# Reordering the per-tile context prefetch on the sync queue in the cross-attention phase

A Trainium2 kernel in raw Bass, reviewed for correctness before it was run.

## The reference

~~~python
import numpy as np
import jax
import jax.numpy as jnp
def _softmax(x, axis=-1):
    return jax.nn.softmax(x, axis=axis)
def _gelu(x):
    return jax.nn.gelu(x, approximate=True)
def _silu(x):
    return jax.nn.silu(x)
def _sigmoid(x):
    return jax.nn.sigmoid(x)
def _layernorm(x, axis=-1, eps=1e-05):
    m = jnp.mean(x, axis=axis, keepdims=True)
    v = jnp.var(x, axis=axis, keepdims=True)
    return (x - m) / jnp.sqrt(v + eps)
def _scatter_add(tgt, idx, src, axis=0):
    return tgt.at[idx].add(src)
def _segment_sum(src, seg, n):
    return jax.ops.segment_sum(src, seg, n)
kernel_name = 'mk_perceiver_d1_seqx_r2_71a59c'
def setup_inputs(seed: int=0):
    np.random.seed(seed)
    _w = jnp.asarray
    def _rec_inputs():
        import jax
        import jax.numpy as jnp
        _rk = jax.random.key(seed)
        x = -0.000125 + 0.9999 * jax.random.normal(jax.random.fold_in(_rk, 1), (16, 64, 1024), jnp.float32)
        _lenS = 64 - jax.random.randint(jax.random.fold_in(_rk, 7), (16,), 0, max(1, 64 // 4) + 1, jnp.int32)
        _lenS2 = 1601 - jax.random.randint(jax.random.fold_in(_rk, 8), (16,), 0, max(1, 1601 // 4) + 1, jnp.int32)
        _ctx_2048P = jax.random.normal(jax.random.fold_in(_rk, 11), (16, 16, 1024), jnp.float32)
        _ctx_2048c = jax.random.dirichlet(jax.random.fold_in(_rk, 511), 0.3 * jnp.ones((16,), jnp.float32), (16, 1601))
        _ctx_2048t = jnp.einsum('bsk,bkd->bsd', _ctx_2048c, _ctx_2048P)
        _ctx_2048t = _ctx_2048t * jax.lax.rsqrt(jnp.mean(jnp.square(_ctx_2048t)) + 1e-12) * 0.953939
        ctx_2048 = -1.52775e-05 + 0.999936 * (_ctx_2048t + 0.3 * jax.random.normal(jax.random.fold_in(_rk, 611), (16, 1601, 1024), jnp.float32))
        return (x, ctx_2048)
    x, ctx_2048 = _rec_inputs()
    def _L0_xattn_setup():
        import jax, jax.numpy as jnp
        import numpy as np
        BN_EPS = 1e-05
        RENORM_EPS = 1e-09
        B, C, M, N = (128, 64, 64, 1024)
        key = jax.random.key(seed)
        k1, k2, k3, k4, k5 = jax.random.split(key, 5)
        x1 = jax.random.normal(k1, (B, C, N), dtype=jnp.float32)
        x2 = jax.random.normal(k2, (B, M, N), dtype=jnp.float32)
        x1_2 = jax.random.normal(k3, (B, M, N), dtype=jnp.float32)
        conv_w = jax.random.normal(k4, (C, C), dtype=jnp.float32) * (1.0 / np.sqrt(C))
        conv_b = jax.random.normal(k5, (C,), dtype=jnp.float32) * 0.01
        bn_gamma = jnp.ones((C,), dtype=jnp.float32)
        bn_beta = jnp.zeros((C,), dtype=jnp.float32)
        return {'x1': x1, 'x2': x2, 'x1_2': x1_2, 'conv_w': conv_w, 'conv_b': conv_b, 'bn_gamma': bn_gamma, 'bn_beta': bn_beta}
    _L0_xattn_all = _L0_xattn_setup()
    _L0_xattn_in = {k: v for k, v in _L0_xattn_all.items() if k in ('conv_w', 'conv_b', 'bn_gamma', 'bn_beta')}
    del _L0_xattn_all
    def _L0_attn_setup():
        import math
        import jax, jax.numpy as jnp
        import numpy as np
        B, T, E = (2, 1024, 1024)
        NUM_HEADS = 16
        H = NUM_HEADS // 2
        D = E // NUM_HEADS
        DEPTH = 12
        LAMBDA_INIT = 0.8 - 0.6 * math.exp(-0.3 * DEPTH)
        EPS = 1e-05
        def _forward(x, Wq, Wk, Wv, Wo, lq1, lk1, lq2, lk2, g):
            Bz, Tl, _ = x.shape
            q = (x @ Wq).reshape(Bz, Tl, H, 2, D)
            k = (x @ Wk).reshape(Bz, Tl, H, 2, D)
            v = (x @ Wv).reshape(Bz, Tl, H, 2 * D)
            scale = D ** (-0.5)
            causal = jnp.tril(jnp.ones((Tl, Tl), dtype=bool))
            def attend(qc, kc):
                s = jnp.einsum('bthd,bshd->bhts', qc, kc) * scale
                s = jnp.where(causal, s, -jnp.inf)
                a = jax.nn.softmax(s, axis=-1)
                return jnp.einsum('bhts,bshe->bthe', a, v)
            o1 = attend(q[..., 0, :], k[..., 0, :])
            o2 = attend(q[..., 1, :], k[..., 1, :])
            lam = jnp.exp(jnp.sum(lq1 * lk1)) - jnp.exp(jnp.sum(lq2 * lk2)) + LAMBDA_INIT
            o = o1 - lam * o2
            o = o * jax.lax.rsqrt(jnp.mean(o * o, axis=-1, keepdims=True) + EPS) * g
            o = o * (1.0 - LAMBDA_INIT)
            return o.reshape(Bz, Tl, E) @ Wo
        key = jax.random.key(seed)
        ks = jax.random.split(key, 10)
        sc = lambda k, shape, std: jax.random.normal(k, shape, dtype=jnp.float32) * std
        return {'x': jax.random.normal(ks[0], (B, T, E), dtype=jnp.float32), 'Wq': sc(ks[1], (E, E), 0.02), 'Wk': sc(ks[2], (E, E), 0.02), 'Wv': sc(ks[3], (E, E), 0.02), 'Wo': sc(ks[4], (E, E), 0.02), 'lambda_q1': sc(ks[5], (D,), 0.1), 'lambda_k1': sc(ks[6], (D,), 0.1), 'lambda_q2': sc(ks[7], (D,), 0.1), 'lambda_k2': sc(ks[8], (D,), 0.1), 'g': jnp.ones((2 * D,), dtype=jnp.float32)}
    _L0_attn_all = _L0_attn_setup()
    _L0_attn_in = {k: v for k, v in _L0_attn_all.items() if k in ('Wq', 'Wk', 'Wv', 'Wo', 'lambda_q1', 'lambda_k1', 'lambda_q2', 'lambda_k2', 'g')}
    del _L0_attn_all
    def _L0_ffn_setup():
        import jax, jax.numpy as jnp
        import numpy as np
        THRESHOLD = 0.05
        ACT_BITS = 4
        QMAX = 2 ** (ACT_BITS - 1) - 1
        EPS = 1e-08
        def ternarize(W, threshold):
            absW = jnp.abs(W)
            delta = threshold * jnp.max(absW)
            mask = absW > delta
            n = jnp.maximum(jnp.sum(mask), 1)
            alpha = jnp.sum(jnp.where(mask, absW, 0.0)) / n
            Wt = alpha * jnp.sign(W) * mask
            return W + jax.lax.stop_gradient(Wt - W)
        def ternary_linear(x, W, b, threshold=THRESHOLD):
            Wq = ternarize(W, threshold)
            return jnp.einsum('bsd,hd->bsh', x, Wq) + b
        def fp4_activation(x):
            scale = jnp.max(jnp.abs(x)) / QMAX + EPS
            q = jnp.clip(jnp.round(x / scale), -QMAX, QMAX) * scale
            return x + jax.lax.stop_gradient(q - x)
        key = jax.random.key(seed)
        k1, k2, k3, k4, k5 = jax.random.split(key, 5)
        B, S, D, H = (2, 2048, 1024, 4096)
        x = jax.random.normal(k1, (B, S, D), dtype=jnp.float32)
        W1 = jax.random.normal(k2, (H, D), dtype=jnp.float32) * (1.0 / np.sqrt(D))
        b1 = jax.random.normal(k3, (H,), dtype=jnp.float32) * 0.02
        W2 = jax.random.normal(k4, (D, H), dtype=jnp.float32) * (1.0 / np.sqrt(H))
        b2 = jax.random.normal(k5, (D,), dtype=jnp.float32) * 0.02
        return {'x': x, 'W1': W1, 'b1': b1, 'W2': W2, 'b2': b2}
    _L0_ffn_all = _L0_ffn_setup()
    _L0_ffn_in = {k: v for k, v in _L0_ffn_all.items() if k in ('W1', 'b1', 'W2', 'b2')}
    del _L0_ffn_all
    return {'x': x, 'ctx_2048': ctx_2048, 'L0_xattn_conv_w': _L0_xattn_in['conv_w'], 'L0_xattn_conv_b': _L0_xattn_in['conv_b'], 'L0_xattn_bn_gamma': _L0_xattn_in['bn_gamma'], 'L0_xattn_bn_beta': _L0_xattn_in['bn_beta'], 'L0_attn_Wq': _L0_attn_in['Wq'], 'L0_attn_Wk': _L0_attn_in['Wk'], 'L0_attn_Wv': _L0_attn_in['Wv'], 'L0_attn_Wo': _L0_attn_in['Wo'], 'L0_attn_lambda_q1': _L0_attn_in['lambda_q1'], 'L0_attn_lambda_k1': _L0_attn_in['lambda_k1'], 'L0_attn_lambda_q2': _L0_attn_in['lambda_q2'], 'L0_attn_lambda_k2': _L0_attn_in['lambda_k2'], 'L0_attn_g': _L0_attn_in['g'], 'L0_ffn_W1': _L0_ffn_in['W1'], 'L0_ffn_b1': _L0_ffn_in['b1'], 'L0_ffn_W2': _L0_ffn_in['W2'], 'L0_ffn_b2': _L0_ffn_in['b2']}
def reference(x, ctx_2048, L0_xattn_conv_w, L0_xattn_conv_b, L0_xattn_bn_gamma, L0_xattn_bn_beta, L0_attn_Wq, L0_attn_Wk, L0_attn_Wv, L0_attn_Wo, L0_attn_lambda_q1, L0_attn_lambda_k1, L0_attn_lambda_q2, L0_attn_lambda_k2, L0_attn_g, L0_ffn_W1, L0_ffn_b1, L0_ffn_W2, L0_ffn_b2):
    import jax
    import jax.numpy as jnp
    def _L0_xattn_ref(x1, x2, x1_2, conv_w, conv_b, bn_gamma, bn_beta):
        import jax, jax.numpy as jnp
        import numpy as np
        BN_EPS = 1e-05
        RENORM_EPS = 1e-09
        B, C, M, N = (128, 64, 64, 1024)
        energy = jnp.einsum('bcn,bmn->bcm', x1, x2)
        attn = jax.nn.softmax(energy, axis=-1)
        attn = attn / (RENORM_EPS + attn.sum(axis=1, keepdims=True))
        x_r = jnp.einsum('bcm,bmn->bcn', attn, x1_2)
        t = x1 - (jnp.einsum('oc,bcn->bon', conv_w, x_r) + conv_b[None, :, None])
        mean = t.mean(axis=(0, 2), keepdims=True)
        var = t.var(axis=(0, 2), keepdims=True)
        t_hat = (t - mean) * jax.lax.rsqrt(var + BN_EPS)
        t_bn = t_hat * bn_gamma[None, :, None] + bn_beta[None, :, None]
        x_r_out = jax.nn.relu(t_bn)
        return x1 + x_r_out
    def _L0_attn_ref(x, Wq, Wk, Wv, Wo, lambda_q1, lambda_k1, lambda_q2, lambda_k2, g):
        import math
        import jax, jax.numpy as jnp
        import numpy as np
        B, T, E = (2, 1024, 1024)
        NUM_HEADS = 16
        H = NUM_HEADS // 2
        D = E // NUM_HEADS
        DEPTH = 12
        LAMBDA_INIT = 0.8 - 0.6 * math.exp(-0.3 * DEPTH)
        EPS = 1e-05
        def _forward(x, Wq, Wk, Wv, Wo, lq1, lk1, lq2, lk2, g):
            Bz, Tl, _ = x.shape
            q = (x @ Wq).reshape(Bz, Tl, H, 2, D)
            k = (x @ Wk).reshape(Bz, Tl, H, 2, D)
            v = (x @ Wv).reshape(Bz, Tl, H, 2 * D)
            scale = D ** (-0.5)
            causal = jnp.tril(jnp.ones((Tl, Tl), dtype=bool))
            def attend(qc, kc):
                s = jnp.einsum('bthd,bshd->bhts', qc, kc) * scale
                s = jnp.where(causal, s, -jnp.inf)
                a = jax.nn.softmax(s, axis=-1)
                return jnp.einsum('bhts,bshe->bthe', a, v)
            o1 = attend(q[..., 0, :], k[..., 0, :])
            o2 = attend(q[..., 1, :], k[..., 1, :])
            lam = jnp.exp(jnp.sum(lq1 * lk1)) - jnp.exp(jnp.sum(lq2 * lk2)) + LAMBDA_INIT
            o = o1 - lam * o2
            o = o * jax.lax.rsqrt(jnp.mean(o * o, axis=-1, keepdims=True) + EPS) * g
            o = o * (1.0 - LAMBDA_INIT)
            return o.reshape(Bz, Tl, E) @ Wo
        return _forward(x, Wq, Wk, Wv, Wo, lambda_q1, lambda_k1, lambda_q2, lambda_k2, g)
    def _L0_ffn_ref(x, W1, b1, W2, b2):
        import jax, jax.numpy as jnp
        import numpy as np
        THRESHOLD = 0.05
        ACT_BITS = 4
        QMAX = 2 ** (ACT_BITS - 1) - 1
        EPS = 1e-08
        def ternarize(W, threshold):
            absW = jnp.abs(W)
            delta = threshold * jnp.max(absW)
            mask = absW > delta
            n = jnp.maximum(jnp.sum(mask), 1)
            alpha = jnp.sum(jnp.where(mask, absW, 0.0)) / n
            Wt = alpha * jnp.sign(W) * mask
            return W + jax.lax.stop_gradient(Wt - W)
        def ternary_linear(x, W, b, threshold=THRESHOLD):
            Wq = ternarize(W, threshold)
            return jnp.einsum('bsd,hd->bsh', x, Wq) + b
        def fp4_activation(x):
            scale = jnp.max(jnp.abs(x)) / QMAX + EPS
            q = jnp.clip(jnp.round(x / scale), -QMAX, QMAX) * scale
            return x + jax.lax.stop_gradient(q - x)
        h = ternary_linear(x, W1, b1)
        h = jax.nn.gelu(h, approximate=False)
        y = ternary_linear(h, W2, b2)
        return fp4_activation(y)
    x = x + _L0_xattn_ref(_layernorm(x, axis=-1), ctx_2048, ctx_2048, L0_xattn_conv_w, L0_xattn_conv_b, L0_xattn_bn_gamma, L0_xattn_bn_beta)
    x = x + _L0_attn_ref(_layernorm(x, axis=-1), L0_attn_Wq, L0_attn_Wk, L0_attn_Wv, L0_attn_Wo, L0_attn_lambda_q1, L0_attn_lambda_k1, L0_attn_lambda_q2, L0_attn_lambda_k2, L0_attn_g)
    x = x + _L0_ffn_ref(_layernorm(x, axis=-1), L0_ffn_W1, L0_ffn_b1, L0_ffn_W2, L0_ffn_b2)
    return x
_drawn_inputs = setup_inputs
def setup_inputs(seed=0):
    import zlib
    import numpy as np
    out = dict(_drawn_inputs(seed))
    spreads = {'L0_xattn_bn_gamma': (1.0, 0.2), 'L0_xattn_bn_beta': (0.0, 0.1), 'L0_attn_g': (1.0, 0.6)}
    factors = {'L0_xattn_conv_b': 8.0,
     'L0_attn_lambda_q1': 8.0,
     'L0_attn_lambda_k1': 3.048,
     'L0_attn_lambda_q2': 3.983,
     'L0_attn_lambda_k2': 5.141}
    for name, (base, spread) in spreads.items():
        noise = np.random.default_rng([zlib.crc32(name.encode()), seed]).standard_normal(out[name].shape)
        drawn = base * np.exp(spread * noise) if base else spread * noise
        out[name] = jnp.asarray(drawn.astype(out[name].dtype))
    for name, factor in factors.items():
        out[name] = (out[name] * factor).astype(out[name].dtype)
    return out
~~~

## The kernel before

This version passed the check below.

Parts that the change does not touch are left out, as marked.

~~~python
from contextlib import ExitStack
import math
import numpy as np
import concourse.bass as bass
from concourse import mybir
F32 = mybir.dt.float32
F16 = mybir.dt.float16
ALU = mybir.AluOpType
ACT = mybir.ActivationFunctionType
AX = mybir.AxisListType
RED = bass.bass_isa.ReduceOp
P = 128
B, C, N = 16, 64, 1024
M = 1601
NT = B * C // P
NC = N // P
BANK = 512
G = (M + BANK - 1) // BANK
MT = (M + P - 1) // P
TAIL = M - (MT - 1) * P
STEPS = 4 * (G - 2) + 1
U_X1, U_AT = 4 * STEPS, 4 * STEPS + 2
UNITS = U_AT + G
TB = 3
USES = UNITS // TB
assert UNITS % (2 * TB) == 0
H = 8
D = 64
HID = 4096
HC = HID // P
WT = HID * N // P // 1024
EPS = 1e-5
LAMBDA_INIT = 0.8 - 0.6 * math.exp(-0.3 * 12)
X_SCALE = 1024.0
H_RANGE = 32000.0
ROUND = 1.5 * 2.0 ** 23
QMAX = 7.0
C_ID, C_PAIR, C_MASK, C_ONE, C_W = 0, P, 2 * P, 2 * P + D, 2 * P + D + P
def constants():
    c = np.zeros((P, C_W), np.float32)
    i = np.arange(P)
    c[:, C_ID:C_ID + P] = np.eye(P)
    c[:, C_PAIR:C_PAIR + P] = 0.5 * (i[:, None] % C == i[None, :] % C)
    c[:, C_MASK:C_MASK + D] = np.where(np.arange(D)[None, :] <= i[:, None] % C, 0.0, -1e30)
    c[:, C_ONE:C_ONE + P] = 1.0
    return c
def build(nc, x, ctx, ctx0T, conv_wT, conv_b, bn_gamma, bn_beta, wqkv, wo, lambdas, g_in, w1t, b1, w2t, b2, consts, out):
    with ExitStack() as stack:
        sem = lambda name: stack.enter_context(nc.semaphore(name))
        BASE = nc.sbuf_base + (-nc.sbuf_base) % 32
        def sb(name, shape, at, dt=F32):
            return nc.alloc_sbuf_tensor_at(name, shape, dt, offset=BASE + at)
        KB = 1024
        ctx_sb = sb("ctx_sb", [P, 2, MT, N], 0)
        ctxT0 = sb("ctxT0", [P, 2, NC, BANK], 104 * KB)
        ctxT = sb("ctxT", [P, 2, 4, BANK], 136 * KB)
        x_t = sb("x_t", [P, N], 152 * KB)
        x1s = sb("x1s", [P, 2, N], 156 * KB)
        x1T = sb("x1T", [P, NC, P], 164 * KB)
        prob = sb("prob", [P, M], 168 * KB)
        xr_sb = sb("xr_sb", [P, N], 168 * KB)
        attnT = sb("attnT", [P, MT, P], 168 * KB + 6432)
        w_buf = sb("w_buf", [P, 2, 1024], 184 * KB)
        tok = sb("tok", [P, NT, N], 120 * KB)
        xo = sb("xo", [P, NT, N], 0)
        x2T = sb("x2T", [P, NC, NT * P], 32 * KB)
        oT = sb("oT", [P, H, NT * P], 64 * KB)
        wqkv_sb = sb("wqkv_sb", [P, 3, NC, P], 104 * KB)
        sm = sb("sm", [P, 2, NT, D], 116 * KB)
        wo_sb = sb("wo_sb", [P, NC, N], 120 * KB)
        qT = sb("qT", [P, NT * P], 152 * KB)
        kT = sb("kT", [P, NT * P], 156 * KB)
        v_sb = sb("v_sb", [P, NT, P], 160 * KB)
        a_bd = sb("a_bd", [P, NT, P], 164 * KB)
        aT = sb("aT", [P, NT, P], 168 * KB)
        o_sq = sb("o_sq", [P, NT, P], 172 * KB)
        o_n = sb("o_n", [P, NT, P], 176 * KB)
        t_out = sb("t_out", [P, 2, 1024], 192 * KB, F16)
        xs = sb("xs", [P, 2, N], 196 * KB)
        x3h = sb("x3h", [P, NC, NT * P], 32 * KB, F16)
        x3l = sb("x3l", [P, NC, NT * P], 48 * KB, F16)
        h_hi = sb("h_hi", [P, HC, NT * P], 64 * KB, F16)
        h_lo = sb("h_lo", [P, HC, NT * P], 128 * KB, F16)
        t_buf = sb("t_buf", [P, 4, 1024], 192 * KB, F16)
        g_buf = sb("g_buf", [P, 2, BANK], 200 * KB)
        b2_bc = sb("b2_bc", [P, N], 200 * KB)
        y = sb("y", [P, NT, N], 32 * KB)
        at = [204 * KB]
        def small(name, shape):
            n = 4 * int(np.prod(shape[1:]))
            t = sb(name, shape, at[0])
            at[0] += n + (-n) % 32
            return t
        cst = small("cst", [P, C_W])
        conv_bd = small("conv_bd", [P, P])
        cols = small("cols", [P, 4])
        mx4 = small("mx4", [P, 4])
        nmx = small("nmx", [P, 1])
        zs = small("zs", [P, 3])
        cs = small("cs", [P, 4 * 8])
        st = small("st", [P, 8, 6])
        mv = small("mv", [P, NT, 2])
        rs = small("rs", [P, 3, NT])
        t8 = small("t8", [P, NT])
        bn = sb("bn", [P, NT, 2, 6], 183 * KB + 576)
        bnm = small("bnm", [P, 8])
        wmx = sb("wmx", [P, 2, WT], 183 * KB + 320)
        thr = small("thr", [P, 3, 2])
        wacc = small("wacc", [P, 2, 2, 4])
        wtot = small("wtot", [P, 4])
        lam_sb = sb("lam_sb", [P, 4 * D + 8], 182 * KB)
        o_cnt = sb("o_cnt", [P, 1024], 180 * KB, F16)
        w_junk = sb("w_junk", [P, 1024], 196 * KB, F16)
        neg_lam = small("neg_lam", [P, 1])
        sx = sb("sx", [P, 4, 2 * NT], 183 * KB + 64)
        al = small("al", [P, 8])
        b1_sb = small("b1_sb", [P, HC])
        ym = small("ym", [P, 24])
        assert BASE + at[0] <= nc.sbuf_usable_end, (at[0], nc.sbuf_usable_end - BASE)
        ident = cst[:, C_ID:C_ID + P]
        ps = stack.enter_context(nc.psum_tensor("ps", [P, 8 * BANK], F32))
        bank = lambda k, n=BANK: ps[:, k * BANK:k * BANK + n]
        s_dram = nc.dram_tensor("s_dram", [NT, P, N], F32).ap()
        n_dram = nc.dram_tensor("n_dram", [NT, P, N], F32).ap()
        t1_dram = nc.dram_tensor("t1_dram", [N, HID], F16).ap()
        t2_dram = nc.dram_tensor("t2_dram", [HID, N], F16).ap()
        x_v = x.rearrange("(t p) n -> t p n", p=P)
        out_v = out.rearrange("(t p) n -> p t n", p=P)
        tiles = lambda w: w.rearrange("(p a) (b n) -> p (a b) n", p=P, n=1024)
        w_v = [tiles(w1t), tiles(w2t)]
        t_v = [tiles(t1_dram), tiles(t2_dram)]
        t1_v = t1_dram.rearrange("(c p) (h f) -> h p c f", p=P, f=P)
        t2_v = t2_dram.rearrange("(h p) n -> h p n", p=P)
        flat = lambda a: a.rearrange("p a n -> p (a n)")
        flat4 = lambda a: a.rearrange("p a b n -> p (a b n)")
        def pick(t, i):
            return t[:, bass.ds(i, 1), :].rearrange("p a n -> p (a n)")
        passed = sem("passed")
        cst_in, x_in, ctxT0_in = sem("cst_in"), sem("x_in"), sem("ctxT0_in")
        ctx_in = [sem(f"ctx_in{g}") for g in range(G)]
        w_in = [sem(f"w_in{i}") for i in range(2)]
        w_used = sem("w_used")
        vec = sem("vec")
        var_ready, root_ready = sem("var_ready"), sem("root_ready")
        x1s_ready, s_ready, s_stored = sem("x1s_ready"), sem("s_ready"), sem("s_stored")
        n_stored = sem("n_stored")
        tr_ready = sem("tr_ready")
        tr_free = [sem(f"tr_free{k}") for k in range(TB)]
        e_done, e0_done = sem("e_done"), sem("e0_done")
        nmax_ready, exp_done, attn_ready = sem("nmax_ready"), sem("exp_done"), sem("attn_ready")
        pv_done = sem("pv_done")
        xr_done = sem("xr_done")
        xr_act, xr_dve = sem("xr_act"), sem("xr_dve")
        cv_done, cv_free = sem("cv_done"), sem("cv_free")
        n_in = sem("n_in")
        bn_st, bn_part, bn_avg, bn_ready = sem("bn_st"), sem("bn_part"), sem("bn_avg"), sem("bn_ready")
        wmax_ready, wmax_all = sem("wmax_ready"), sem("wmax_all")
        s_in = [sem(f"s_in{i}") for i in range(2)]
        relu_done, xs_ready = sem("relu_done"), sem("xs_ready")
        x2_tr, x2_act, x2_dve = sem("x2_tr"), sem("x2_act"), sem("x2_dve")
        wqkv_in = [sem(f"wqkv_in{i}") for i in range(3)]
        wo_in = sem("wo_in")
        q_done, k_done, v_done, s_done = sem("q_done"), sem("k_done"), sem("v_done"), sem("s_done")
        at_done, o_done, ot_done = sem("at_done"), sem("o_done"), sem("ot_done")
        q_out = [sem("q_act"), sem("q_dve")]
        k_out = [sem("k_act"), sem("k_dve")]
        v_out = [sem("v_act"), sem("v_dve")]
        a_out = [sem("a_act"), sem("a_dve")]
        oT_out = [sem("oT_act"), sem("oT_dve")]
        sh_ready, p_ready, a_ready = sem("sh_ready"), sem("p_ready"), sem("a_ready")
        sq_done, on_ready = sem("sq_done"), sem("on_ready")
        lam_ready, lam_exp, tz = sem("lam_ready"), sem("lam_exp"), sem("tz")
        w2_in = [sem(f"w2_in{i}") for i in range(2)]
        t_ready, t_counted = sem("t_ready"), sem("t_counted")
        t_stored = [sem(f"t_stored{i}") for i in range(2)]
        pr_done, x3_done, x3_tr, x3_hi, x3_lo = sem("pr_done"), sem("x3_done"), sem("x3_tr"), sem("x3_hi"), sem("x3_lo")
        tot_ready, tot_sum, al_ready = sem("tot_ready"), sem("tot_sum"), sem("al_ready")
        bmax_ready, bmax_all = sem("bmax_ready"), sem("bmax_all")
        t_in = [sem(f"t_in{k}") for k in range(4)]
        b2_in = sem("b2_in")
        h_done, g_ready, h_high, h_ready = sem("h_done"), sem("g_ready"), sem("h_high"), sem("h_ready")
        t2_used, y_done, y_out, y_max, y_all = sem("t2_used"), sem("y_done"), sem("y_out"), sem("y_max"), sem("y_all")
        z_ready, q_ready, d_vec, out_stored = sem("z_ready"), sem("q_ready"), sem("d_vec"), sem("out_stored")
        def apart(eng):
            eng.sem_inc(passed, 1)
        class Own:
            def __init__(self, eng, s, start=0):
                self.eng, self.s, self.start, self.n = eng, s, start, 0
            def done(self, ins):
                ins.then_inc(self.s, 1)
                self.n += 1
                self.eng.wait_ge(self.s, self.start + self.n)
        block = stack.enter_context(nc.Block())
        @block.sync
        def _(sp):
            sp.dma_start(x_t[:, :], x_v[0]).then_inc(x_in, 16)
            sp.dma_start(cst[:, :], consts).then_inc(cst_in, 16)
            def load_ctx(p, g):
                t0, nt = 4 * g, (4 if g < G - 1 else 1)
                for b in range(2):
                    src = ctx[bass.ds(2 * p + b, 1), t0 * P:min(M, (t0 + nt) * P), :]
                    if nt > 1:
                        sp.dma_start(ctx_sb[:, b, t0:t0 + nt, :], src.rearrange("a (t p) n -> p (a t) n", p=P))\
                          .then_inc(ctx_in[g], 16)
                    else:
                        sp.dma_start(ctx_sb[0:TAIL, b, t0, :], src.rearrange("a p n -> p (a n)"))\
                          .then_inc(ctx_in[g], 16)
            def load_ctxT0(p):
                for b in range(2):
                    sp.dma_start(ctxT0[:, b, :, :], ctx0T[bass.ds(2 * p + b, 1)].rearrange("a (c p) m -> p (a c) m", p=P))\
                      .then_inc(ctxT0_in, 16)
            load_ctxT0(0)
            load_ctx(0, 1)
            for b in range(2):
                r = slice(C * b, C * b + C)
                sp.dma_start(conv_bd[r, r], conv_wT).then_inc(cst_in, 16)
                for i, a in enumerate((conv_b, bn_gamma, bn_beta)):
                    sp.dma_start(cols[r, i:i + 1], a.rearrange("(p a) -> p a", a=1)).then_inc(cst_in, 16)
            sp.dma_start(cols[:, 3:4], g_in.rearrange("(p a) -> p a", a=1)).then_inc(cst_in, 16)
            sp.dma_start(b1_sb[:, :], b1).then_inc(cst_in, 16)
            sp.dma_start(lam_sb[:, 0:4 * D], lambdas.partition_broadcast(P)).then_inc(cst_in, 16)
            for g in (2, 3, 0):
                load_ctx(0, g)
            def load_a(p, u):
                sp.wait_ge(e0_done, p)
                apart(sp)
                load_ctxT0(p)
                for n, g in enumerate((1, 2, 3, 0)):
                    sp.wait_ge(pv_done, G * p + (n + 1 - G))
                    apart(sp)
                    load_ctx(p, g)
                sp.wait_ge(cv_free, 2 * p)
                apart(sp)
                sp.dma_start(n_dram[bass.ds(p - 1, 1)].rearrange("a p n -> p (a n)"), x1s[:, u, :])\
                  .then_inc(n_stored, 16)
            with sp.Fori(0, NT // 2 - 1) as i:
                load_a(2 * i + 1, 0)
                load_a(2 * i + 2, 1)
            load_a(NT - 1, 0)
            sp.wait_ge(e_done, STEPS * NT)
            sp.wait_ge(n_stored, 16 * NT)
            sp.dma_start(tok[:, 0:NT - 1, :], n_dram[0:NT - 1].rearrange("t p n -> p t n")).then_inc(n_in, 16)
            sp.wait_ge(s_stored, 16 * NT)
            sp.wait_ge(pv_done, G * NT)
            for i in range(2):
                h4 = slice(4 * i, 4 * i + 4)
                sp.dma_start(xo[:, h4, :], s_dram[h4].rearrange("t p n -> p t n")).then_inc(s_in[i], 16)
            for i in range(3):
                sp.dma_start(wqkv_sb[:, i], wqkv[0, :, i]).then_inc(wqkv_in[i], 16)
            sp.wait_ge(w_used, 2 * WT)
            def load_w2(h, i):
                sp.dma_start(w_buf[:, i % 2, :], pick(w_v[i // 4], 4 * h + i % 4)).then_inc(w2_in[i % 2], 16)
            load_w2(0, 0)
            load_w2(0, 1)
            sp.wait_ge(relu_done, NT)
            sp.wait_ge(xs_ready, NT)
            sp.dma_start(wo_sb[:, :, :], wo.rearrange("(c p) n -> p c n", p=P)).then_inc(wo_in, 16)
            def refill(h, last):
                for i in range(8):
                    if i == 1 and not last:
                        sp.wait_ge(q_done, 2 * h + 2)
                        sp.dma_start(wqkv_sb[:, 0], wqkv[bass.ds(h + 1, 1), :, 0].rearrange("a p c f -> p (a c) f"))\
                          .then_inc(wqkv_in[0], 16)
                    if i == 4 and not last:
                        sp.wait_ge(k_done, 2 * h + 2)
                        sp.dma_start(wqkv_sb[:, 1], wqkv[bass.ds(h + 1, 1), :, 1].rearrange("a p c f -> p (a c) f"))\
                          .then_inc(wqkv_in[1], 16)
                    if i == 7 and not last:
                        sp.wait_ge(v_done, 2 * h + 2)
                        sp.dma_start(wqkv_sb[:, 2], wqkv[bass.ds(h + 1, 1), :, 2].rearrange("a p c f -> p (a c) f"))\
                          .then_inc(wqkv_in[2], 16)
                    sp.wait_ge(t_ready, 8 * h + i + 1)
                    apart(sp)
                    if i < 6:
                        load_w2(h, i + 2)
                    elif not last:
                        load_w2(h + 1, i - 6)
                    sp.dma_start(pick(t_v[i // 4], 4 * h + i % 4), t_out[:, i % 2, :]).then_inc(t_stored[i % 2], 16)
            with sp.Fori(0, H - 1) as h:
                refill(h, False)
            refill(H - 1, True)
            for i in range(2):
                sp.wait_ge(t_stored[i], 16 * WT)
            sp.wait_ge(t_counted, 2 * WT)
            sp.wait_ge(x3_tr, 2 * NT)
            for k in range(4):
                sp.dma_start(t_buf[:, k, :].rearrange("p (c f) -> p c f", f=P), t1_v[k]).then_inc(t_in[k], 16)
            with sp.Fori(1, HC // 4) as i:
                for k in range(4):
                    sp.wait_ge(h_done, 8 * i + (2 * k - 6))
                    sp.dma_start(t_buf[:, k, :].rearrange("p (c f) -> p c f", f=P),
                                 t1_v[bass.ds(4 * i + k, 1)].rearrange("a p c f -> p (a c) f")).then_inc(t_in[k], 16)
            for k in range(4):
                sp.wait_ge(h_done, 2 * HC - 6 + 2 * k)
                sp.dma_start(t_buf[:, k, :], t2_v[k]).then_inc(t_in[k], 16)
            sp.wait_ge(h_ready, 2 * HC + 2)
            sp.dma_start(b2_bc[:, :], b2.partition_broadcast(P)).then_inc(b2_in, 16)
            with sp.Fori(1, HC // 4) as i:
                for k in range(4):
                    sp.wait_ge(t2_used, 4 * i + (k - 3))
                    sp.dma_start(t_buf[:, k, :], t2_v[bass.ds(4 * i + k, 1)].rearrange("a p n -> p (a n)"))\
                      .then_inc(t_in[k], 16)
            for k in range(4):
                if k < 3:
                    sp.wait_ge(t2_used, HC + k - 3)
                else:
                    sp.wait_ge(y_done, 8)
                sp.dma_start(t_buf[:, k, :], t2_v[k]).then_inc(t_in[k], 16)
            with sp.Fori(1, HC // 4) as i:
                for k in range(4):
                    sp.wait_ge(t2_used, 4 * i + (HC - 1 + k - 3))
                    sp.dma_start(t_buf[:, k, :], t2_v[bass.ds(4 * i + k, 1)].rearrange("a p n -> p (a n)"))\
                      .then_inc(t_in[k], 16)
            for t in range(NT):
                sp.wait_ge(q_ready, t + 1)
                sp.dma_start(out_v[:, t, :], xo[:, t, :]).then_inc(out_stored, 16)
            sp.wait_ge(out_stored, 16 * NT)
        @block.gpsimd
        def _(pool):
            for b in range(2):
                pool.memset(conv_bd[C * b:C * b + C, C * (1 - b):C * (1 - b) + C], 0.0).then_inc(tz, 1)
            pool.wait_ge(wmax_ready, 2)
            pool.partition_all_reduce(thr[:, 0, :], thr[:, 1, :], P, RED.max).then_inc(wmax_all, 1)
            pool.wait_ge(bmax_ready, 1)
            pool.partition_all_reduce(al[:, 0:1], al[:, 1:2], P, RED.max).then_inc(bmax_all, 1)
            pool.wait_ge(y_max, 1)
            pool.partition_all_reduce(ym[:, 17:18], ym[:, 16:17], P, RED.max).then_inc(y_all, 1)
        @block.scalar
        def _(act):
            A = act.activation
            def sqrt(n, view=slice(0, NT)):
                act.wait_ge(var_ready, n)
                A(rs[:, 1, view], rs[:, 0, view], ACT.Sqrt).then_inc(root_ready, 1)
            def load_w(p, i):
                act.dma_start(w_buf[:, i % 2, :], pick(w_v[i // 4], 4 * p + i % 4)).then_inc(w_in[i % 2], 16)
            load_w(0, 0)
            load_w(0, 1)
            act.sem_inc(n_stored, 16)
            sqrt(1, slice(0, 1))
            for u in (0, 2):
                act.wait_ge(tr_ready, u + 1)
                c = slice(3 * u, min(3 * u + 3, NC))
                n = (c.stop - c.start) * P
                A(flat(x1T[:, c, :]), bank(5 + u, n), ACT.Copy).then_inc(tr_free[u], 1)
            act.wait_ge(s_ready, 1)
            act.dma_start(s_dram[0], x_t[:, :]).then_inc(s_stored, 16)
            act.wait_ge(s_stored, 16)
            act.dma_start(x_t[:, :], x_v[1]).then_inc(x_in, 16)
            def tile_a(p, par, nxt):
                for s in range(STEPS):
                    if s >= 2:
                        act.wait_ge(e_done, STEPS * p + (s - 1))
                    for k in (0, 2):
                        u = 4 * s + k
                        n = BANK if s < STEPS - 1 else 4 * TAIL
                        act.wait_ge(tr_ready, UNITS * p + (TB + u + 1))
                        A(ctxT[:, s % 2, k, 0:n], bank(5 + u % TB, n), ACT.Copy).then_inc(tr_free[u % TB], 1)
                    i = s - 1
                    if i >= 0 and not (nxt is None and i >= 6):
                        act.wait_ge(w_used, 8 * p + (i + 1))
                        load_w(p + (i + 2) // 8, (i + 2) % 8)
                    if s == 4 and nxt is not None:
                        act.wait_ge(var_ready, p + 2)
                        A(rs[:, 1, 0:1], rs[:, 0, 0:1], ACT.Sqrt).then_inc(root_ready, 1)
                    if s == 6 and nxt is not None:
                        act.wait_ge(s_ready, p + 2)
                        act.dma_start(s_dram[bass.ds(p + 1, 1)].rearrange("a p n -> p (a n)"), x_t[:, :])\
                           .then_inc(s_stored, 16)
                    if s == 8 and nxt:
                        act.wait_ge(s_stored, 16 * p + 32)
                        act.dma_start(x_t[:, :], x_v[bass.ds(p + 2, 1)].rearrange("a p n -> p (a n)")).then_inc(x_in, 16)
                if nxt is not None:
                    act.wait_ge(tr_ready, UNITS * p + (TB + U_X1 + 1))
                    A(flat(x1T[:, 0:4, :]), bank(5 + U_X1 % TB), ACT.Copy).then_inc(tr_free[U_X1 % TB], 1)
                act.wait_ge(nmax_ready, p + 1)
                A(prob[:, 0:BANK], bank(par), ACT.Exp, bias=nmx[:, 0:1], accum_out=zs[:, 0:1]).then_inc(exp_done, 1)
                A(prob[:, BANK:M], ps[:, 2 * BANK:BANK + M], ACT.Exp, bias=nmx[:, 0:1], accum_out=zs[:, 1:2])\
                    .then_inc(exp_done, 1)
                act.wait_ge(xr_done, p + 1)
                A(xr_sb[:, 0:BANK], bank(2), ACT.Copy).then_inc(xr_act, 1)
            with act.Fori(0, NT // 2 - 1) as i:
                tile_a(2 * i, 0, True)
                tile_a(2 * i + 1, 1, True)
            tile_a(NT - 2, 0, False)
            tile_a(NT - 1, 1, None)
            act.wait_ge(lam_ready, 1)
            A(lam_sb[:, 4 * D + 2:4 * D + 4], lam_sb[:, 4 * D:4 * D + 2], ACT.Exp).then_inc(lam_exp, 1)
            sqrt(NT + 1, slice(0, 1))
            act.wait_ge(bn_ready, 1)
            for hb in range(2):
                if hb == 0:
                    act.wait_ge(n_in, 16)
                for t in range(4 * hb, 4 * hb + 4):
                    src = tok[:, t, :] if t < NT - 1 else x1s[:, 1, :]
                    A(tok[:, t, :], src, ACT.Relu, bias=bnm[:, 7:8], scale=bnm[:, 6:7]).then_inc(relu_done, 1)
                act.wait_ge(var_ready, NT + 2 + hb)
                A(rs[:, 1, 0:4], rs[:, 0, 0:4], ACT.Sqrt).then_inc(root_ready, 1)
                for t in range(4 * hb, 4 * hb + 4):
                    act.wait_ge(x2_tr, 2 * t + 1)
                    A(x2T[:, 0:4, P * t:P * t + P], bank(4 + 2 * (t % 2)).rearrange("p (c n) -> p c n", n=P), ACT.Copy)\
                        .then_inc(x2_act, 1)
            def count(h, i):
                act.wait_ge(t_counted, 8 * h + i)
                act.wait_ge(t_ready, 8 * h + i + 1)
                A(o_cnt[:, :], t_out[:, i % 2, :], ACT.Square, accum_out=wacc[:, i // 4, 1, i % 4:i % 4 + 1])\
                    .then_inc(t_counted, 1)
            def finish(h):
                act.wait_ge(at_done, 2 * h - 1)
                A(flat(aT[:, 0:4, :]), bank(6), ACT.Copy).then_inc(a_out[0], 1)
                act.wait_ge(o_done, h)
                A(flat(o_sq[:, :, :]), ps[:, 4 * BANK:6 * BANK], ACT.Square).then_inc(sq_done, 1)
                act.wait_ge(var_ready, h + (NT + 3))
                A(rs[:, 1, :], rs[:, 0, :], ACT.Sqrt).then_inc(root_ready, 1)
            def put_oT(h):
                act.wait_ge(ot_done, 2 * h - 1)
                apart(act)
                A(pick(oT, h - 1)[:, 0:BANK], bank(6), ACT.Copy, scale=cols[:, 3:4]).then_inc(oT_out[0], 1)
            def exps(h):
                act.wait_ge(sh_ready, h + 1)
                A(flat4(sm[:, :, :, :]), flat4(sm[:, :, :, :]), ACT.Exp, scale=float(D) ** -0.5).then_inc(p_ready, 1)
            def head(h, first):
                count(h, 0)
                count(h, 1)
                act.wait_ge(q_done, 2 * h + 1)
                A(qT[:, 0:BANK], bank(0), ACT.Copy).then_inc(q_out[0], 1)
                for i in range(2, 4):
                    count(h, i)
                act.wait_ge(k_done, 2 * h + 1)
                A(kT[:, 0:BANK], bank(2), ACT.Copy).then_inc(k_out[0], 1)
                count(h, 4)
                if not first:
                    finish(h)
# ... lines 433 to 454 left out
            with act.Fori(0, HC // 4) as i:
                for k in range(4):
                    for j in range(2):
                        n = 2 * k + j
                        act.wait_ge(h_done, 8 * i + (n + 1))
                        act.wait_ge(h_ready, 8 * i + (n + 1))
                        apart(act)
                        A(g_buf[:, j, :], bank(n), ACT.Gelu, bias=b1_sb[:, bass.ds(4 * i + k, 1)],
                          scale=al[:, 2:3]).then_inc(g_ready, 1)
# ... lines 464 to 467 left out
        def _(pe):
# ... lines 469 to 476 left out
            def energies0(p, par, chunks):
# ... lines 478 to 481 left out
                if c == NC - 1:
                    ins.then_inc(e0_done, 1)
            for k in range(TB):
                pe.wait_ge(tr_free[k], 1)
# ... lines 486 to 624 left out
            def head(h, first):
# ... lines 626 to 651 left out
                for j in range(2):
                    pe.wait_ge(k_out[j], h + 1)
                apart(pe)
                for t in range(NT):
                    for b in range(2):
# ... lines 657 to 744 left out
        def _(dve):
            V = dve
# ... lines 747 to 753 left out
            def stats(o):
# ... lines 755 to 757 left out
                V.wait_ge(vec, o.start + o.n)
                apart(V)
                o.done(V.bn_aggr(mv[:, 0, :], st[:, 0:2, :]))
                V.tensor_scalar(rs[:, 0, 0:1], mv[:, 0, 1:2], EPS, None, ALU.add).then_inc(var_ready, 1)
# ... lines 762 to 776 left out
            VEC_A = 26
            V.wait_ge(cst_in, 16 * 12)
            def tile_a(p, par, nxt):
                o = Own(V, vec, VEC_A * p + VEC0)
                for s in range(STEPS):
# ... lines 782 to 792 left out
                    if s == 1:
                        V.wait_ge(e0_done, p + 1)
                        o.done(V.tensor_reduce(mx4[:, 0:1], bank(par), AX.X, ALU.max))
                    if s == 2 and nxt:
# ... lines 797 to 829 left out
                for hf in range(2):
# ... lines 831 to 834 left out
                    V.wait_ge(cv_free, 2 * p + (hf + 1))
                    apart(V)
                    V.bn_stats(bn[:, bass.ds(p, 1), hf, :].rearrange("p a n -> p (a n)"), tt).then_inc(bn_st, 1)
                if nxt:
# ... lines 839 to 865 left out
            L = 4 * D
# ... lines 867 to 977 left out
            VEC_H = 16 + 6 + 2
            VEC_HF = VEC_H + 6
# ... lines 980 to 1054 left out
_INS = ("x", "ctx", "ctx0T", "conv_wT", "conv_b", "bn_gamma", "bn_beta", "wqkv", "wo", "lambdas", "g", "w1t", "b1", "w2t", "b2",
        "consts")
def kernel(x, ctx_2048, L0_xattn_conv_w, L0_xattn_conv_b, L0_xattn_bn_gamma, L0_xattn_bn_beta, L0_attn_Wq, L0_attn_Wk,
# ... lines 1058 to 1073 left out
    aps = [nc.dram_tensor(f"in_{n}", arrays[f"in_{n}"].shape, mybir.dt.from_np(arrays[f"in_{n}"].dtype),
                          kind="ExternalInput").ap() for n in _INS]
    out = nc.dram_tensor("out", (B * C, N), F32, kind="ExternalOutput").ap()
# ... lines 1077 to 1080 left out
~~~

## The change

The prefetch routine `load_a` refills the on-chip context for tile p while tile p-1 is finishing. The change issues the four `load_ctx` groups first, each as soon as the matching group of the attention-times-context product releases it, and sends the pre-transposed block `ctxT0` after them. The last `pv_done` wait covers all of tile p-1, whose group-0 energies come earlier on the tensor engine. The separate `e0_done` wait is therefore dropped, leaving the sync engine one wait and one `apart` fewer per tile.

~~~diff
--- before.py
+++ after.py
@@ -221,15 +221,13 @@
             sp.dma_start(lam_sb[:, 0:4 * D], lambdas.partition_broadcast(P)).then_inc(cst_in, 16)
             for g in (2, 3, 0):
                 load_ctx(0, g)
             def load_a(p, u):
-                sp.wait_ge(e0_done, p)
-                apart(sp)
-                load_ctxT0(p)
                 for n, g in enumerate((1, 2, 3, 0)):
                     sp.wait_ge(pv_done, G * p + (n + 1 - G))
                     apart(sp)
                     load_ctx(p, g)
+                load_ctxT0(p)
                 sp.wait_ge(cv_free, 2 * p)
                 apart(sp)
                 sp.dma_start(n_dram[bass.ds(p - 1, 1)].rearrange("a p n -> p (a n)"), x1s[:, u, :])\
                   .then_inc(n_stored, 16)
~~~

## The check

The check is the build for the chip, then a run in the instruction-level simulator with its race detector on. The run must end, and the outputs must be finite and agree with the reference within bounds. The ways it can end:

A. it passes
B. a data race: two accesses to the same memory (SBUF, PSUM or DRAM) that nothing orders, a PSUM bank conflict among them
C. a semaphore race: a wait that different increments can meet, or an increment or clear that is not ordered with a wait and can change what the wait sees
D. deadlock or hang: instructions wait on each other for ever, whether the build finds the cycle, the simulator stops, or the run times out
E. NaN or inf turns up in an output or on the way
F. wrong values: finite, but they differ from the reference by more than the check allows
G. a read of memory that was never written or still holds another tile's data, or an access out of bounds
H. the build refuses the kernel: no space, an operand or instruction that the hardware rules do not allow, or a check of the builder such as low-precision accumulation
I. the chip stops the program with an error

## The review, before the run

**Overwrite of `ctxT0` (safe).** `ctxT0` is single-buffered. SP writes it and `energies0` on PE reads it. The old guard was `sp.wait_ge(e0_done, p)`. The new load follows `sp.wait_ge(pv_done, G * p + (n + 1 - G))` at n = 3, which is `pv_done >= 4p`. That means every PV group of tiles 0..p-1 is done. PV(p-1) needs the softmax of tile p-1, which needs `energies0(p-1)`. The Trainium skill's TensorE page says matmuls start and complete in program order, so the last PV increment covers the older reads. No write-after-read race appears.

**Semaphore counts (safe).** `ctxT0_in` still gets two DMAs of 16 per tile: 32 from the prologue and 32 per `load_a`. `e0_done` keeps its DVE waiter, `V.wait_ge(e0_done, p + 1)`. Per-group `ctx_in`, `n_stored` and `cv_free` counts are unchanged. Addresses, shapes and numerics are untouched.

**Liveness (the doubtful part).** The old guard needed only tile p-1's group-0 energies, which finish by about step 1 of that tile. `ctxT0` for tile p was therefore loading during the steps of tile p-1. Now it is not requested until all four PV groups of tile p-1 are done. The question is whether PE consumes `ctxT0(p)` before it finishes PV(p-1). The PE loop body is not shown, but several visible lines point that way:

- `U_X1, U_AT = 4 * STEPS, 4 * STEPS + 2` numbers the next tile's x1 transposes (units 36 and 37) before this tile's attention transposes (38 to 41).
- ACT copies `x1T[:, 0:4, :]` for the next tile before `act.wait_ge(nmax_ready, p + 1)`, so the next stationary operand is being prepared before the softmax.
- Group-0 energies alternate between `bank(par)` for par 0 and 1. This lets `energies0(p+1)` write one bank while `Exp` for tile p still reads the other. If `energies0(p+1)` always followed PV(p), the softmax would need no second bank.
- `energies0(p, par, chunks)` takes a chunk list and increments only at `c == NC - 1`, so the work is meant to be split into pieces that fill PE stalls. The longest visible stall is the softmax of tile p, before its PV.

Suppose the first chunks of `energies0(1)` sit before PV(0) in PE's stream.

- PE must see `ctxT0_in >= 64`, but the prologue supplied only 32.
- SP in `load_a(1, 0)` stops at n = 0 on `pv_done >= 4 + 1 - 4 = 1`.
- `pv_done` is 0 until PE runs PV(0) group 1, which lies behind the blocked chunks.
- ACT finishes both exps and stops at `xr_done >= 1`. DVE stops as well.

This cycle closes on tile 0. If the chunks are instead interleaved among the PV groups, SP gets further, but any chunk ahead of the last group still closes the cycle, because the load now requires `pv_done >= 4`. Only if every chunk of `energies0(p)` follows all of PV(p-1) is the change merely slower.

The old order fits this reading. It put `load_ctxT0(p)` ahead of every PV wait, and the host pre-transposes group 0 so that its energies need neither `ctx_sb` nor PE transposes. That is what running ahead of PV requires.

**SP queue order.** SP executes in order, so no later instruction can issue the `ctxT0` load early. No other engine loads it.

**Least trust.** The place that deserves the least trust is `load_ctxT0(p)` after the `pv_done` loop. Dropping the wait looks justified for safety, since `pv_done` implies `e0_done`. Moving the load, however, makes a producer wait for work that probably comes after its own consumer.

Chances: A 0.24, B 0.04, C 0.02, D 0.66, E 0.01, F 0.01, G 0.01, H 0.01, I 0.00.

Forecast: D.

## The result

The version deadlocked.

~~~text
DeadlockException: Deadlock detected!
simulate(): machine quiescent with 45 timeline(s) still parked — deadlock:
  core 0 I-148: parked on SemWait { wait: SyncWait { sync_type: semaphore, id: 127, ant_name: Some("pv_done"), wait_mode: sem_ge_reg, wait_value: None, wait_reg: Some("SP_tmp_145") }, receive_overhead_ns: 0 }
  core 0 I-1875: parked on DeviceAcquire { device: Engine { engine: PE, component: WAIT_STAGE }, role: OTHER, parts: DeviceParts { mask: 65535, mode: 0 } }
  core 0 I-1875: parked on SemWait { wait: SyncWait { sync_type: semaphore, id: 103, ant_name: Some("ctxT0_in"), wait_mode: sem_ge_reg, wait_value: None, wait_reg: Some("PE_tmp_1872") }, receive_overhead_ns: 29 }
  core 0 I-1876: parked on DeviceAcquire { device: Engine { engine: PE, component: WAIT_STAGE }, role: OTHER, parts: DeviceParts { mask: 65535, mode: 0 } }
  core 0 I-1877: parked on DeviceAcquire { device: Engine { engine: PE, component: WAIT_STAGE }, role: OTHER, parts: DeviceParts { mask: 65535, mode: 0 } }
  core 0 I-1878: parked on DeviceAcquire { device: Engine { engine: PE, component: WAIT_STAGE }, role: OTHER, parts: DeviceParts { mask: 65535, mode: 0 } }
  core 0 I-1879: parked on DeviceAcquire { device: Engine { engine: PE, component: WAIT_STAGE }, role: OTHER, parts: DeviceParts { mask: 65535, mode: 0 } }
  core 0 I-1880: parked on DeviceAcquire { device: Engine { engine: PE, component: WAIT_STAGE }, role: OTHER, parts: DeviceParts { mask: 65535, mode: 0 } }
  core 0 I-1881: parked on DeviceAcquire { device: Engine { engine: PE, component: WAIT_STAGE }, role: OTHER, parts: DeviceParts { mask: 65535, mode: 0 } }
  core 0 I-1882: parked on DeviceAcquire { device: Engine { engine: PE, component: WAIT_STAGE }, role: OTHER, parts: DeviceParts { mask: 65535, mode: 0 } }
  core 0 I-1883: parked on DeviceAcquire { device: Engine { engine: PE, component: ISSUE_QUEUE }, role: OTHER, parts: DeviceParts { mask: 65535, mode: 0 } }
  core 0 I-5001: parked on SemWait { wait: SyncWait { sync_type: semaphore, id: 118, ant_name: Some("tr_ready"), wait_mode: sem_ge_reg, wait_value: None, wait_reg: Some("DVE_tmp_4998") }, receive_overhead_ns: 7 }
  core 0 I-5003: parked on DeviceAcquire { device: Engine { engine: DVE, component: WAIT_STAGE }, role: OTHER, parts: DeviceParts { mask: 65535, mode: 0 } }
  core 0 I-6785: parked on DeviceAcquire { device: Engine { engine: Pool, component: WAIT_STAGE }, role: OTHER, parts: DeviceParts { mask: 65535, mode: 0 } }
[cut]
~~~

## The repair

A later version passed the same check. Against the failing version:

~~~diff
--- before.py
+++ after.py
@@ -215,32 +215,37 @@
                 r = slice(C * b, C * b + C)
                 sp.dma_start(conv_bd[r, r], conv_wT).then_inc(cst_in, 16)
                 for i, a in enumerate((conv_b, bn_gamma, bn_beta)):
                     sp.dma_start(cols[r, i:i + 1], a.rearrange("(p a) -> p a", a=1)).then_inc(cst_in, 16)
             sp.dma_start(cols[:, 3:4], g_in.rearrange("(p a) -> p a", a=1)).then_inc(cst_in, 16)
             sp.dma_start(b1_sb[:, :], b1).then_inc(cst_in, 16)
             sp.dma_start(lam_sb[:, 0:4 * D], lambdas.partition_broadcast(P)).then_inc(cst_in, 16)
             for g in (2, 3, 0):
                 load_ctx(0, g)
-            def load_a(p, u):
+            sp.wait_ge(e0_done, 1)
+            load_ctxT0(1)
+            def load_a(p, u, nxt):
                 for n, g in enumerate((1, 2, 3, 0)):
                     sp.wait_ge(pv_done, G * p + (n + 1 - G))
                     apart(sp)
                     load_ctx(p, g)
-                load_ctxT0(p)
+                if nxt:
+                    sp.wait_ge(e0_done, p + 1)
+                    apart(sp)
+                    load_ctxT0(p + 1)
                 sp.wait_ge(cv_free, 2 * p)
                 apart(sp)
                 sp.dma_start(n_dram[bass.ds(p - 1, 1)].rearrange("a p n -> p (a n)"), x1s[:, u, :])\
                   .then_inc(n_stored, 16)
             with sp.Fori(0, NT // 2 - 1) as i:
-                load_a(2 * i + 1, 0)
-                load_a(2 * i + 2, 1)
-            load_a(NT - 1, 0)
+                load_a(2 * i + 1, 0, True)
+                load_a(2 * i + 2, 1, True)
+            load_a(NT - 1, 0, False)
             sp.wait_ge(e_done, STEPS * NT)
             sp.wait_ge(n_stored, 16 * NT)
             sp.dma_start(tok[:, 0:NT - 1, :], n_dram[0:NT - 1].rearrange("t p n -> p t n")).then_inc(n_in, 16)
             sp.wait_ge(s_stored, 16 * NT)
             sp.wait_ge(pv_done, G * NT)
             for i in range(2):
                 h4 = slice(4 * i, 4 * i + 4)
                 sp.dma_start(xo[:, h4, :], s_dram[h4].rearrange("t p n -> p t n")).then_inc(s_in[i], 16)
             for i in range(3):
~~~

## Which parts matter

Each of these was run through the same check:

- the repair without its part at lines 229 to 229 (from `load_ctxT0(p)`) of the failing version: gave wrong values ("output 0 (16, 64, 1024): relative error 2.328e-01 (under 2e-2 is asked for); farthest at (7, 54, 164): -1.2065156698226929 for 5.638581275939941")

## Why

**The fault.** SP issues its instructions in order, and the change put `load_ctxT0(p)` behind the loop that waits `sp.wait_ge(pv_done, G * p + (n + 1 - G))`. In the version before, it stood ahead of that loop, and the one wait before it in that call was `sp.wait_ge(e0_done, p)`. SP is the only engine seen to load `ctxT0`.

**Code order.**
- On SP, inside `load_a(p, u)`, the four `pv_done` waits come first and the `ctxT0` load second. With G = 4 the waits ask for 4p-3, 4p-2, 4p-1 and 4p.
- On PE, the `ctxT0_in` wait for tile p stands before the last PV increment of tile p-1. The PE lines are left out above, but the message shows this: PE is parked on `ctxT0_in` at I-1875 while SP is parked on `pv_done` at I-148, and the PE instructions after I-1875 are queued behind it.

So PE waits for a load that SP issues later in its stream. SP waits for a PV increment that PE issues later in its own stream. Neither can move.

**Counting it out.** NT is 8. The prologue call `load_ctxT0(0)` makes two DMAs, so `ctxT0_in` is 32. In the first trip (i = 0) the first call is `load_a(1, 0)`, whose thresholds are 1, 2, 3 and 4, and only after the fourth does tile 1's load raise `ctxT0_in` to 64. PE's code order does not depend on timing, so the cycle should close on this first hand-over. Both thresholds are register-held (`wait_value: None`), so the message does not print them. The register does place SP inside the `Fori`, because the last call has a constant p.

DVE's wait on `tr_ready` fits a stalled PE, which supplies its transposes. Pool's entry shows no cause of its own, and the rest of the message is cut.

**What the repair does.** It runs the `ctxT0` load one tile ahead.
- `sp.wait_ge(e0_done, 1)` and `load_ctxT0(1)` in the prologue supply tile 1 with no PV wait. Everything tile 0 needs has already been issued by SP.
- `load_ctxT0(p + 1)` sits behind `pv_done >= 4p`, that is PV of tile p-1. The repaired kernel ran to the end, so PE does not stop for that data before PV of tile p-1 is done. This removes the cycle rather than hiding it.
- `sp.wait_ge(e0_done, p + 1)` keeps the single buffer from being overwritten before tile p's group-0 energies have read it.
- `nxt` stops the last call from loading a tile 8 that does not exist. Loads are tiles 0 and 1 in the prologue and 2 to 7 in six calls, eight in all, the same number as before.

**What the partial run decides.** With `load_ctxT0(p)` left in place and the rest of the repair applied, the kernel ran to the end with wrong values. The early prologue load alone therefore breaks the cycle. Tile 1 was then loaded twice, so `ctxT0_in` reached tile 2's count while the buffer held tile 1, and each later tile read its predecessor's group-0 keys. The farthest element is in batch 7, which belongs to tile 3, one of the tiles 2 to 7 that this reading says are affected. The `p + 1` index is what makes the data correct.

**Not settled.** No run removed the `e0_done` wait from the finished repair, so whether PE's order would already cover it is not settled. The partial run had no `e0_done` wait in `load_a`, and it was reported for wrong values, not for a race. Moving `load_ctxT0(p)` back ahead of the `pv_done` loop with its old wait is the version before the change, which passed. Which of the four `pv_done` thresholds SP held is not printed.

## On a chip

Yes, it would hang on a chip: both waits are real semaphore waits in in-order instruction streams, and neither engine can reach the increment the other needs. This rests on the code and the message; the Trainium skill's "Debugging Trainium Hangs" page names unsatisfiable semaphore waits among the causes of kernel hangs, reported as a timeout or status 1204.

## The review in hindsight

The review was right in letter and mechanism. The deciding step was to split safety from liveness: having shown that `pv_done >= 4p` covers the old readers, it went on to ask "whether PE consumes `ctxT0(p)` before it finishes PV(p-1)". It answered from visible lines: `bank(par)` alternating for group-0 energies, `U_X1` numbered ahead of `U_AT`, and the chunk argument of `energies0`. It also gave the cycle in the form the message shows, PE on `ctxT0_in` and SP on `pv_done`.

Some of its detail is not confirmed. It placed SP at n = 0 and ACT at `xr_done >= 1` under one assumed order. The message prints no threshold, and no ACT line appears before the cut. The review allowed for this by noting that any chunk ahead of the last PV group closes the same cycle, so the forecast did not depend on the guess.

## What to carry to other kernels

When a prefetch is moved behind another wait on the same in-order queue, check two things separately: that the new wait still protects the old readers, and that the wait can be met without the data being fetched. A stronger wait can make a redundant guard safe to drop and still deadlock the kernel, if the consumer reads the new data before it raises that semaphore. When a load is shifted a tile ahead, shift its index too: a semaphore counts arrivals, not contents, and a repeated load passed the wait here and gave wrong values.
